# A change to a kernel

A Trainium2 kernel in Tile for eight cores. Each change is traced through the code before it is run; then its result is given, and at the end why.

## The inputs

From the reference program:

~~~python
kernel_name = 'mk_adj_preln_d4_adj_r2_d3ea9e'
~~~

The reference program's inputs, by name, type and shape, before any split over the cores:

~~~text
x: bfloat16 [8, 1024, 256]
adj: bfloat16 [8, 1024, 1024]
L0_gnn_Wq_w: bfloat16 [256, 256]
L0_gnn_Wq_b: bfloat16 [256]
L0_gnn_Wk_w: bfloat16 [256, 256]
L0_gnn_Wk_b: bfloat16 [256]
L0_gnn_Wv_w: bfloat16 [256, 256]
L0_gnn_Wv_b: bfloat16 [256]
L1_gnn_w: bfloat16 [256, 256]
L2_gnn_W: bfloat16 [256, 512]
L3_gnn_Wv: bfloat16 [256, 256]
L3_gnn_bv: bfloat16 [256]
L3_gnn_aw: bfloat16 [512, 1]
L3_gnn_ab: bfloat16 [1]
L3_gnn_Wk: bfloat16 [3, 256, 256]
L3_gnn_bk: bfloat16 [3, 256]
~~~

## The kernel

This version passes the check below.

~~~python
from concourse import mybir
from concourse.masks import make_identity
from concourse.libnrt import (
    PhysicalAddress,
    get_dma_mask_from_physical,
    logical_to_physical_core_id,
)
BF = mybir.dt.bfloat16
F32 = mybir.dt.float32
ALU = mybir.AluOpType
ACT = mybir.ActivationFunctionType
P = 128
NC = 8
D = 256
LN_EPS = 1e-5
SHARD = ("core_a", "core_b", "hbm")
def input_shard_spec():
    return {"x": (SHARD, None, None), "adj": (SHARD, None, None)}
def kernel(tc, ins, outs):
    nc = tc.nc
    out = outs[0]
    x, adj = ins["x"], ins["adj"]
    with (
        tc.sbuf_pool(name="sb", bufs=1) as sb,
        tc.sbuf_pool(name="wk", bufs=3) as wk,
        tc.psum_pool(name="ps", bufs=1) as ps,
        nc.allow_low_precision("bf16 matmul operands"),
        nc.allow_non_contiguous_dma("bias columns"),
    ):
        def mmtile(name):
            return ps.tile([P, 512], F32, name=name, tag="mm", bufs=4)
        def mmtile_bf(name):
            return ps.tile([P, 1024], BF, name=name, tag="mm", bufs=4)
        def acctile(name, w=512):
            return ps.tile([P, w], F32, name=name, tag="acc", bufs=4)
        V, S, G, T, SY = nc.vector, nc.scalar, nc.gpsimd, nc.tensor, nc.sync
        S.preload_act_table_set("natural_log_exp_and_others")
        order = tc.manual_schedule()
        order.__enter__()
        xin = [sb.tile([P, 2, D], BF, name=f"xin{g}") for g in range(4)]
        xr = x[0].rearrange("(c p) d -> p c d", p=P)
        wq = sb.tile([P, 2, D], BF, name="wq")
        wkk = sb.tile([P, 2, D], BF, name="wkk")
        bkc = sb.tile([P, 2], BF, name="bkc")
        bqc = sb.tile([P, 2], BF, name="bqc")
        adjn = [[sb.tile([P, 4, D], BF, name=f"adjn{half}{q}") for q in range(4)] for half in range(2)]
        wv = sb.tile([P, 2, D], BF, name="wv")
        bvb = sb.tile([P, D], BF, name="bvb")
        def load_adj(half, q):
            SY.dma_start(out=adjn[half][q][:], in_=adj[0, half * 512:(half + 1) * 512, q * D:(q + 1) * D].rearrange("(k p) m -> p k m", p=P))
        S.dma_start(out=wq[:], in_=ins["L0_gnn_Wq_w"][:].rearrange("(o p) d -> p o d", p=P))
        S.dma_start(out=bqc[:], in_=ins["L0_gnn_Wq_b"][:].rearrange("(o p) -> p o", p=P))
        S.dma_start(out=bkc[:], in_=ins["L0_gnn_Wk_b"][:].rearrange("(o p) -> p o", p=P))
        for g in range(4):
            SY.dma_start(out=xin[g][:], in_=xr[:, 2 * g:2 * g + 2, :])
            if g == 1:
                SY.dma_start(out=wkk[:], in_=ins["L0_gnn_Wk_w"][:].rearrange("(o p) d -> p o d", p=P))
        load_adj(0, 0)
        load_adj(0, 1)
        SY.dma_start(out=wv[:], in_=ins["L0_gnn_Wv_w"][:].rearrange("(o p) d -> p o d", p=P))
        load_adj(0, 2)
        load_adj(0, 3)
        SY.dma_start(out=bvb[:], in_=ins["L0_gnn_Wv_b"][:].unsqueeze(0).to_broadcast([P, D]))
        for q in range(4):
            load_adj(1, q)
        ident = sb.tile([P, P], BF, name="ident")
        make_identity(nc, ident[:])
        w1 = sb.tile([P, 2, D], BF, name="w1")
        SY.dma_start(out=w1[:], in_=ins["L1_gnn_w"][:].rearrange("(f p) o -> p f o", p=P))
        w2 = sb.tile([P, 2, 512], BF, name="w2")
        SY.dma_start(out=w2[:], in_=ins["L2_gnn_W"][:].rearrange("(o p) f -> p o f", p=P))
        wk3 = sb.tile([P, 3, 2, D], BF, name="wk3")
        SY.dma_start(out=wk3[:].rearrange("p k f o -> p (k f) o"), in_=ins["L3_gnn_Wk"][:].rearrange("k (f p) o -> p (k f) o", p=P))
        u = sb.tile([P, 2, 2], F32, name="u")
        ub = sb.tile([P, 2], F32, name="ub")
        ubs = sb.tile([P, 2], F32, name="ubs")
        ush = sb.tile([P, 2, 3], BF, name="ush")
        u2b = sb.tile([P, 2, P], BF, name="u2b")
        bks = sb.tile([P, D], F32, name="bks")
        wv3 = sb.tile([P, 2, D], BF, name="wv3")
        awb = sb.tile([P, 512], BF, name="awb")
        bv3b = sb.tile([P, D], BF, name="bv3b")
        abb = sb.tile([P, 1], BF, name="abb")
        bk3 = sb.tile([P, 3, D], BF, name="bk3")
        G.dma_start(out=wv3[:], in_=ins["L3_gnn_Wv"][:].rearrange("(f p) o -> p f o", p=P))
        G.dma_start(out=awb[:], in_=ins["L3_gnn_aw"][:, :].rearrange("a b -> b a").to_broadcast([P, 512]))
        G.dma_start(out=bv3b[:], in_=ins["L3_gnn_bv"][:].unsqueeze(0).to_broadcast([P, D]))
        G.dma_start(out=abb[:], in_=ins["L3_gnn_ab"][:].unsqueeze(0).to_broadcast([P, 1]))
        for k in range(3):
            G.dma_start(out=bk3[:, k], in_=ins["L3_gnn_bk"][k:k + 1].to_broadcast([P, D]))
        epsc = sb.tile([P, 1], F32, name="epsc")
        V.memset(epsc[:], LN_EPS)
        ones = sb.tile([P, P], BF, name="ones")
        V.memset(ones[:], 1.0)
        vaug = sb.tile([P, NC, 257], BF, name="vaug")
        V.memset(vaug[:, :, 256:257], 1.0)
        g2 = sb.tile([P, NC, 257], BF, name="g2")
        V.memset(g2[:, :, 256:257], 1.0)
        wtile = sb.tile([P, 512], BF, name="wtile")
        V.memset(wtile[:], 1.0)
        def stats(xa, c0, tag):
            st = wk.tile([P, 2, 6], F32, name=f"st{tag}", tag="st")
            mv = wk.tile([P, 2, 2], F32, name=f"mv{tag}", tag="mv")
            for k in range(2):
                V.bn_stats(out=st[:, k, :], in_=xa[:, c0 + k, :])
            for k in range(2):
                V.bn_aggr(out=mv[:, k, :], in_=st[:, k, :])
            return mv
        def rsqrt(mv, tag):
            rstd = wk.tile([P, 2], F32, name=f"rstd{tag}", tag="rstd")
            lnv = wk.tile([P, 2], F32, name=f"lnv{tag}", tag="lnv")
            S.activation(out=lnv[:], in_=mv[:, :, 1], func=ACT.Ln, bias=epsc[:], scale=1.0)
            S.activation(out=rstd[:], in_=lnv[:], func=ACT.Exp, scale=-0.5)
            return rstd
        def norm(xa, c0, h, tag, dve=False, alldve=False):
            mv = stats(xa, c0, tag)
            yield
            if alldve:
                rstd = rsqrt(mv, tag)
                yield
                for k in range(2):
                    V.tensor_scalar(out=h[:, c0 + k, :], in0=xa[:, c0 + k, :], scalar1=mv[:, k, 0:1], scalar2=rstd[:, k:k + 1], op0=ALU.subtract, op1=ALU.mult)
                yield
                return
            nm = wk.tile([P, 2], F32, name=f"nm{tag}", tag="nm")
            G.tensor_scalar(out=nm[:], in0=mv[:, :, 0], scalar1=-1.0, scalar2=None, op0=ALU.mult)
            rstd = rsqrt(mv, tag)
            nmr = wk.tile([P, 2], F32, name=f"nmr{tag}", tag="nmr")
            G.tensor_tensor(out=nmr[:], in0=nm[:], in1=rstd[:], op=ALU.mult)
            yield
            if dve:
                V.tensor_scalar(out=h[:, c0 + 1, :], in0=xa[:, c0 + 1, :], scalar1=mv[:, 1, 0:1], scalar2=rstd[:, 1:2], op0=ALU.subtract, op1=ALU.mult)
            for k in range(1 if dve else 2):
                S.activation(out=h[:, c0 + k, :], in_=xa[:, c0 + k, :], func=ACT.Relu, bias=nmr[:, k:k + 1], scale=rstd[:, k:k + 1])
            yield
        h0 = sb.tile([P, NC, D], BF, name="h0", tag="h", bufs=2)
        h0T = [sb.tile([P, 2, 512], BF, name=f"h0T{g}", tag=f"hT{g}", bufs=2) for g in range(2)]
        def norm0(c0, late=False):
            g, b = c0 // 2, 0
            mv = stats(xin[g], b, f"a{c0}")
            if late:
                yield
            rstd = rsqrt(mv, f"a{c0}")
            yield
            yield [V.tensor_scalar(out=h0[:, c0 + k, :], in0=xin[g][:, b + k, :], scalar1=mv[:, k, 0:1], scalar2=rstd[:, k:k + 1], op0=ALU.subtract, op1=ALU.mult) for k in range(2)]
        def tr(h, c0, n, name):
            pt = mmtile_bf(name)
            for d in range(2):
                for k in range(n):
                    T.transpose(out=pt[:, (d * n + k) * P:(d * n + k + 1) * P], in_=h[:, c0 + k, d * P:(d + 1) * P], identity=ident[:])
            return pt[:, 0:2 * n * P].rearrange("p (d n) -> p d n", d=2)
        mt = sb.tile([P, 2, D], BF, name="mt")
        qk = sb.tile([P, 2], BF, name="qk")
        wvt = sb.tile([P, 2, D], BF, name="wvt")
        kb = sb.tile([P, 2], F32, name="kb")
        kpT = sb.tile([P, 2, 1024], BF, name="kpT")
        tk = sb.tile([P, NC], F32, name="tk")
        x0b = sb.tile([P, NC, D], F32, name="x0b", tag="xa")
        x1 = sb.tile([P, NC, D], F32, name="x1", tag="xb")
        h1 = sb.tile([P, NC, D], BF, name="h1", tag="h", bufs=2)
        adjT = [[sb.tile([P, 2, 512], BF, name=f"adjT{half}_{q}") for q in range(4)] for half in range(2)]
        def aT(mc, half):
            return adjT[half][mc // 2][:, mc % 2, :]
        def tr_adj(half, q, eng, acc=False):
            pa = ps.tile([P, 1024], BF, name=f"pa{half}{q}", tag="acc", bufs=4) if acc else mmtile_bf(f"pa{half}{q}")
            for m in range(2):
                for k in range(4):
                    T.transpose(out=pa[:, m * 512 + k * P:m * 512 + (k + 1) * P], in_=adjn[half][q][:, k, m * P:(m + 1) * P], identity=ident[:])
            src = pa[:].rearrange("p (m n) -> p m n", m=2)
            if eng == "later":
                return lambda: S.copy(out=adjT[half][q][:], in_=src)
            if eng == "v":
                V.tensor_copy(out=adjT[half][q][:], in_=src)
            else:
                S.copy(out=adjT[half][q][:], in_=src)
        def kprime(half, eng, between=None):
            pkp = {}
            for i in range(2):
                pkp[i] = mmtile(f"pkp{half}{i}")
            for d in range(2):
                for i in range(2):
                    T.matmul(pkp[i][:], lhsT=mt[:, d, i * P:(i + 1) * P], rhs=h0T[half][:, d, :], start=(d == 0), stop=(d == 1))
            if between:
                between()
            for i in range(2):
                dst = kpT[:, i, half * 512:(half + 1) * 512]
                if eng[i] == "v":
                    V.tensor_scalar(out=dst, in0=pkp[i][:], scalar1=kb[:, i:i + 1], scalar2=None, op0=ALU.add)
                else:
                    S.activation(out=dst, in_=pkp[i][:], func=ACT.Identity, bias=kb[:, i:i + 1], scale=1.0)
        def keybias(half):
            pq = mmtile(f"pq{half}")
            for c in range(4):
                for d in range(2):
                    cc = half * 4 + c
                    T.matmul(pq[:, c:c + 1], lhsT=h0T[half][:, d, c * P:(c + 1) * P], rhs=qk[:, d:d + 1], start=(d == 0), stop=(d == 1))
            V.tensor_copy(out=tk[:, half * 4:half * 4 + 4], in_=pq[:, 0:4])
        def values(pr, eng):
            pv = mmtile(f"pv{pr}")
            for k in range(2):
                c = 2 * pr + k
                for d in range(2):
                    T.matmul(pv[:, k * 256:(k + 1) * 256], lhsT=h0T[c // 4][:, d, (c % 4) * P:(c % 4 + 1) * P], rhs=wvt[:, d, :], start=(d == 0), stop=(d == 1))
            src = pv[:].rearrange("p (c d) -> p c d", c=2)
            if eng == "v":
                V.tensor_copy(out=vaug[:, 2 * pr:2 * pr + 2, 0:256], in_=src)
            else:
                S.copy(out=vaug[:, 2 * pr:2 * pr + 2, 0:256], in_=src)
        deg = sb.tile([P, NC], F32, name="deg")
        part = [sb.tile([P, 4, D], F32, name=f"dsum{g}") for g in range(2)]
        def deg_g(half):
            a = adjn[half]
            G.tensor_tensor(out=part[half][:], in0=a[0][:], in1=a[1][:], op=ALU.add)
            for q in (2, 3):
                G.tensor_tensor(out=part[half][:], in0=part[half][:], in1=a[q][:], op=ALU.add)
        rdeg = sb.tile([P, NC], F32, name="rdeg")
        rdb = sb.tile([P, 1024], F32, name="rdb")
        dg = [sb.tile([P, P], BF, name=f"dg{c}") for c in range(NC)]
        prd = {}
        def degs(half):
            sl = slice(4 * half, 4 * half + 4)
            V.tensor_reduce(out=deg[:, sl], in_=part[half][:], op=ALU.add, axis=mybir.AxisListType.X)
            V.tensor_scalar(out=rdeg[:, sl], in0=deg[:, sl], scalar1=1e-6, scalar2=None, op0=ALU.max)
            V.reciprocal(out=rdeg[:, sl], in_=rdeg[:, sl])
        def diag(c, eng):
            if eng == "g":
                G.tensor_scalar(out=dg[c][:], in0=ident[:], scalar1=rdeg[:, c:c + 1], scalar2=None, op0=ALU.mult)
            else:
                S.activation(out=dg[c][:], in_=ident[:], func=ACT.Copy, scale=rdeg[:, c:c + 1])
        def degb_mm(half):
            prd[half] = mmtile(f"prd{half}")
            for k in range(4):
                T.matmul(prd[half][:, k * P:(k + 1) * P], lhsT=ones[:], rhs=dg[4 * half + k][:], start=True, stop=True)
        def degb_ev(half):
            V.tensor_copy(out=rdb[:, half * 512:(half + 1) * 512], in_=prd[half][:])
        wT = {}
        po = {}
        def score(half, k, late=False):
            pst = mmtile(f"ps{half}{k}")
            for d in range(2):
                T.matmul(pst[:], lhsT=kpT[:, d, k * P:(k + 1) * P], rhs=h0T[half][:, d, :], start=(d == 0), stop=(d == 1))
            ex = wk.tile([P, 512], BF, name=f"ex{half}{k}", tag="ex")
            S.activation(out=ex[:], in_=pst[:], func=ACT.Exp, bias=tk[:, k:k + 1], scale=1.0)
            def weigh():
                w = wk.tile([P, 512], BF, name=f"w{half}{k}", tag="w", bufs=6)
                V.tensor_tensor(out=w[:], in0=ex[:], in1=aT(k, half), op=ALU.mult)
                wT[half, k] = w
            return weigh if late else weigh()
        def pv_mm(half, i, k):
            if (half, i) not in po:
                po[half, i] = acctile(f"po{half}{i}", 257)
            T.matmul(po[half, i][:], lhsT=wT[half, k][:, i * P:(i + 1) * P], rhs=vaug[:, k, :], start=(k == 0), stop=(k == NC - 1))
        def pv(half, k):
            for i in range(4):
                pv_mm(half, i, k)
        rs0 = {}
        def epi0a(half, i):
            c = half * 4 + i
            rs0[c] = wk.tile([P, 1], F32, name=f"rs{c}", tag="rs", bufs=4)
            V.reciprocal(out=rs0[c][:], in_=po[half, i][:, 256:257])
        def epi0b(half, i):
            c = half * 4 + i
            V.scalar_tensor_tensor(out=x1[:, c, :], in0=po[half, i][:, 0:256], scalar=rs0[c][:], in1=x0b[:, c, :], op0=ALU.mult, op1=ALU.add)
        upr = [sb.tile([P, D], BF, name=f"upr{i}") for i in range(6)]
        def uprod(i):
            src, a = ((wv3[:, 0, :], wv3[:, 1, :], bv3b[:])[i // 2], i % 2)
            dst = ub[:, a:a + 1] if i >= 4 else u[:, i // 2, a:a + 1]
            V.scalar_tensor_tensor(out=upr[i][:], in0=src, scalar=1.0, in1=awb[:, a * 256:(a + 1) * 256], op0=ALU.mult, op1=ALU.mult, accum_out=dst)
        def ufin():
            V.tensor_tensor(out=ub[:, 1:2], in0=ub[:, 1:2], in1=abb[:], op=ALU.add)
            V.tensor_copy(out=ush[:, :, 0], in_=u[:, :, 0])
            V.tensor_tensor(out=ub[:, 1:2], in0=ub[:, 1:2], in1=ub[:, 0:1], op=ALU.add)
            V.tensor_scalar(out=ush[:, :, 1], in0=u[:, :, 0], scalar1=0.2, scalar2=None, op0=ALU.mult)
            V.tensor_scalar(out=ush[:, :, 2], in0=u[:, :, 1], scalar1=-0.2, scalar2=None, op0=ALU.mult)
            V.tensor_scalar(out=ubs[:, 0:1], in0=ub[:, 1:2], scalar1=0.8, scalar2=None, op0=ALU.mult)
            V.tensor_scalar(out=ubs[:, 1:2], in0=ub[:, 1:2], scalar1=-0.2, scalar2=-27.631021, op0=ALU.mult, op1=ALU.add)
            for f in range(2):
                V.tensor_scalar(out=u2b[:, f, :], in0=ones[:], scalar1=u[:, f, 1:2], scalar2=None, op0=ALU.mult)
        def h0_tr(half):
            pts = [ps.tile([P, 1024], BF, name=f"pt{half}{d}", tag="acc", bufs=4) for d in range(2)]
            for d in range(2):
                for k in range(4):
                    T.transpose(out=pts[d][:, k * P:(k + 1) * P], in_=h0[:, 4 * half + k, d * P:(d + 1) * P], identity=ident[:])
            V.tensor_scalar(out=h0T[half][:, 0, :], in0=pts[0][:, 0:512], scalar1=0.0, scalar2=None, op0=ALU.max)
            S.activation(out=h0T[half][:, 1, :], in_=pts[1][:, 0:512], func=ACT.Relu)
        n0, n2 = norm0(0), norm0(2)
        next(n0)
        next(n2)
        warm = mmtile("warm")
        for i in range(7):
            T.matmul(warm[:], lhsT=ones[:], rhs=wtile[:], start=True, stop=True)
        for i in range(2):
            pm = mmtile(f"pm{i}")
            for o in range(2):
                T.matmul(pm[:, 0:256], lhsT=wkk[:, o, i * P:(i + 1) * P], rhs=wq[:, o, :], start=(o == 0), stop=(o == 1))
            S.copy(out=mt[:, i, :], in_=pm[:, 0:256])
        pk = mmtile("pk")
        def biascols():
            for i in range(2):
                for o in range(2):
                    T.matmul(pk[:, i:i + 1], lhsT=wq[:, o, i * P:(i + 1) * P], rhs=bkc[:, o:o + 1], start=(o == 0), stop=(o == 1))
                for o in range(2):
                    T.matmul(pk[:, 2 + i:3 + i], lhsT=wkk[:, o, i * P:(i + 1) * P], rhs=bqc[:, o:o + 1], start=(o == 0), stop=(o == 1))
            S.copy(out=kb[:], in_=pk[:, 0:2])
            S.copy(out=qk[:], in_=pk[:, 2:4])
        next(n0)
        next(n2)
        h0_tr(0)
        n4 = norm0(4)
        next(n4)
        n6 = norm0(6, late=True)
        next(n6)
        biascols()
        kprime(0, "sv")
        ta = tr_adj(0, 0, "later", acc=True)
        keybias(0)
        next(n6)
        ta()
        next(n4)
        next(n6)
        tr_adj(0, 1, "v", acc=True)
        w00 = score(0, 0, late=True)
        w01 = score(0, 1, late=True)
        pvw = mmtile_bf("pvw")
        for o in range(2):
            for d in range(2):
                T.transpose(out=pvw[:, d * 256 + o * P:d * 256 + (o + 1) * P], in_=wv[:, o, d * P:(d + 1) * P], identity=ident[:])
        V.tensor_copy(out=wvt[:], in_=pvw[:, 0:512].rearrange("p (d o) -> p d o", d=2))
        h0_tr(1)
        w00()
        w01()
        score(0, 2)
        for c in range(NC):
            G.tensor_tensor(out=x0b[:, c, :], in0=xin[c // 2][:, c % 2, :], in1=bvb[:], op=ALU.add)
        G.tensor_tensor(out=bks[:], in0=bk3[:, 0, :], in1=bk3[:, 1, :], op=ALU.add)
        G.tensor_tensor(out=bks[:], in0=bks[:], in1=bk3[:, 2, :], op=ALU.add)
        values(0, "v")
        tr_adj(0, 2, "s", acc=True)
        kprime(1, "vs")
        values(1, "v")
        score(0, 3)
        deg_g(0)
        deg_g(1)
        pv(0, 0)
        keybias(1)
        tr_adj(0, 3, "v")
        pv(0, 1)
        score(0, 4)
        values(2, "v")
        pv(0, 2)
        score(0, 5)
        uprod(0)
        uprod(1)
        pv(0, 3)
        values(3, "s")
        score(0, 6)
        uprod(2)
        uprod(3)
        pv(0, 4)
        score(0, 7)
        uprod(4)
        uprod(5)
        tr_adj(1, 0, "s")
        score(1, 0)
        def last(half):
            for i in range(4):
                for k in range(5, NC):
                    pv_mm(half, i, k)
                epi0a(half, i)
                if i:
                    epi0b(half, i - 1)
                if half and i == 2:
                    next(nb4)
            epi0b(half, 3)
        last(0)
        tr_adj(1, 1, "s")
        score(1, 1)
        score(1, 2)
        tr_adj(1, 2, "v")
        pv(1, 0)
        nb0 = norm(x1, 0, h1, "b0")
        nb2 = norm(x1, 2, h1, "b2")
        nb4 = norm(x1, 4, h1, "b4")
        nb6 = norm(x1, 6, h1, "b6")
        next(nb0)
        score(1, 3)
        pv(1, 1)
        next(nb0)
        tr_adj(1, 3, "v")
        score(1, 4)
        pv(1, 2)
        next(nb2)
        score(1, 5)
        pv(1, 3)
        score(1, 6)
        score(1, 7)
        pv(1, 4)
        next(nb2)
        next(nb0)
        next(nb2)
        w2t = sb.tile([P, 4, D], BF, name="w2t")
        pw2 = mmtile_bf("pw2")
        for f in range(4):
            for o in range(2):
                T.transpose(out=pw2[:, f * 256 + o * P:f * 256 + (o + 1) * P], in_=w2[:, o, f * P:(f + 1) * P], identity=ident[:])
        last(1)
        next(nb4)
        next(nb6)
        next(nb4)
        next(nb6)
        next(nb6)
        S.copy(out=w2t[:], in_=pw2[:].rearrange("p (f o) -> p f o", f=4))
        def agg(acc, h, half, mcs):
            for mc in mcs:
                for f in range(2):
                    T.matmul(acc[half][f][:], lhsT=h[:, mc, f * P:(f + 1) * P], rhs=aT(mc, half), start=(mc == 0), stop=(mc == NC - 1))
        x2 = sb.tile([P, NC, D], F32, name="x2", tag="xa")
        h2 = sb.tile([P, NC, D], BF, name="h2", tag="h", bufs=2)
        acc = [[acctile(f"ag1{half}{f}") for f in range(2)] for half in range(2)]
        ags = {}
        def ev1(half, eng="ss"):
            ag = wk.tile([P, 2, 512], BF, name=f"ag1s{half}", tag="ag", bufs=2)
            for f in range(2):
                (S.copy if eng[f] == "s" else V.tensor_copy)(out=ag[:, f, :], in_=acc[half][f][:])
            for q in range(2):
                ags[half, q] = ag[:, :, q * 256:(q + 1) * 256]
        def ev1p(half, q):
            ag = wk.tile([P, 2, 256], BF, name=f"ag1p{half}{q}", tag=f"agp{q}", bufs=1)
            for f in range(2):
                S.copy(out=ag[:, f, :], in_=acc[half][f][:, q * 256:(q + 1) * 256])
            ags[half, q] = ag
        nn = {}
        def out1(half, pr):
            ag = ags[half, pr]
            pw = mmtile(f"pw1{half}{pr}")
            for k in range(2):
                for f in range(2):
                    T.matmul(pw[:, k * 256:(k + 1) * 256], lhsT=ag[:, f, k * P:(k + 1) * P], rhs=w1[:, f, :], start=(f == 0), stop=(f == 1))
            c0 = half * 4 + pr * 2
            V.tensor_tensor(out=x2[:, c0:c0 + 2, :], in0=pw[:].rearrange("p (c d) -> p c d", c=2), in1=x1[:, c0:c0 + 2, :], op=ALU.add)
            nn[c0] = norm(x2, c0, h2, f"c{c0}")
            next(nn[c0])
        agg(acc, h1, 0, range(0, 4))
        agg(acc, h1, 1, range(0, 4))
        degs(0)
        degs(1)
        for c in range(4):
            diag(c, "g")
        agg(acc, h1, 0, range(4, 8))
        ev1(0, "sv")
        for c in range(4, 8):
            diag(c, "s")
        agg(acc, h1, 1, range(4, 6))
        out1(0, 0)
        out1(0, 1)
        agg(acc, h1, 1, range(6, 8))
        ev1p(1, 0)
        next(nn[0])
        ev1p(1, 1)
        next(nn[0])
        degb_mm(0)
        degb_mm(1)
        out1(1, 0)
        next(nn[2])
        next(nn[2])
        out1(1, 1)
        x3 = sb.tile([P, NC, D], F32, name="x3", tag="xb")
        h3 = sb.tile([P, NC, D], BF, name="h3", tag="h", bufs=2)
        h2T = [sb.tile([P, 2, 512], BF, name=f"h2T{g}", tag=f"hT{g}", bufs=2) for g in range(2)]
        acc = [[acctile(f"ag2{half}{f}") for f in range(2)] for half in range(2)]
        pw = {}
        ag2 = {}
        def ev2(half):
            ag = wk.tile([P, 2, 512], BF, name=f"ag2s{half}", tag="ag", bufs=2)
            for f in range(2):
                V.tensor_tensor(out=ag[:, f, :], in0=acc[half][f][:], in1=rdb[:, half * 512:(half + 1) * 512], op=ALU.mult)
            for q in range(2):
                ag2[2 * half + q] = ag[:, :, q * 256:(q + 1) * 256]
        def ev2p(half):
            for q in range(2):
                ag = wk.tile([P, 2, 256], BF, name=f"ag2p{half}{q}", tag=f"agp{q}", bufs=1)
                sl = slice(q * 256, (q + 1) * 256)
                for f in range(2):
                    V.tensor_tensor(out=ag[:, f, :], in0=acc[half][f][:, sl], in1=rdb[:, half * 512 + q * 256:half * 512 + (q + 1) * 256], op=ALU.mult)
                ag2[2 * half + q] = ag
        def self2(p):
            pw[p] = mmtile(f"pw2{p}")
            for k in range(2):
                cc = 2 * p + k
                for f in range(2):
                    T.matmul(pw[p][:, k * 256:(k + 1) * 256], lhsT=h2T[cc // 4][:, f, (cc % 4) * P:(cc % 4 + 1) * P], rhs=w2t[:, f, :], start=(k == 0 and f == 0), stop=False, skip_group_check=True)
        def out2(p):
            for k in range(2):
                for f in range(2):
                    T.matmul(pw[p][:, k * 256:(k + 1) * 256], lhsT=ag2[p][:, f, k * P:(k + 1) * P], rhs=w2t[:, 2 + f, :], start=False, stop=(f == 1), skip_group_check=True)
            c0 = 2 * p
            V.scalar_tensor_tensor(out=x3[:, c0:c0 + 2, :], in0=pw[p][:].rearrange("p (c d) -> p c d", c=2), scalar=0.0, in1=x2[:, c0:c0 + 2, :], op0=ALU.max, op1=ALU.add)
            nn[c0] = norm(x3, c0, h3, f"d{c0}", dve=p == 2, alldve=p == 3)
            if p < 3:
                next(nn[c0])
        def h2_tr(half):
            src = tr(h2, 4 * half, 4, f"ph2{half}")
            (S.copy if half else V.tensor_copy)(out=h2T[half][:], in_=src)
        next(nn[4])
        agg(acc, h2, 0, range(0, 2))
        agg(acc, h2, 1, range(0, 2))
        h2_tr(0)
        next(nn[4])
        next(nn[6])
        agg(acc, h2, 0, range(2, 4))
        agg(acc, h2, 1, range(2, 4))
        next(nn[6])
        degb_ev(0)
        degb_ev(1)
        ufin()
        agg(acc, h2, 0, range(4, 8))
        ev2(0)
        h3T = [sb.tile([P, 2, 256], BF, name=f"h3T{p}") for p in range(4)]
        gB = sb.tile([P, 1024], BF, name="gB")
        ec = [sb.tile([P, 4, 2], F32, name=f"ec{g}") for g in range(2)]
        epi = [sb.tile([P, 4], F32, name=f"epi{g}") for g in range(2)]
        z1 = sb.tile([P, NC, D], F32, name="z1", tag="xa")
        rsx = sb.tile([P, NC], F32, name="rsx")
        y = sb.tile([P, NC, D], BF, name="y")
        alT = [[sb.tile([P, 512], BF, name=f"al{half}_{j}") for j in range(NC)] for half in range(2)]
        def h3_tr(p, eng="s"):
            src = tr(h3, 2 * p, 2, f"ph3{p}")
            if eng == "s":
                S.activation(out=h3T[p][:], in_=src, func=ACT.Relu)
            else:
                V.tensor_scalar(out=h3T[p][:], in0=src, scalar1=0.0, scalar2=None, op0=ALU.max)
        def rowfac(half):
            pg = mmtile(f"pg{half}")
            for k in range(2):
                for f in range(2):
                    T.matmul(pg[:, k * 256:(k + 1) * 256], lhsT=u2b[:, f, :], rhs=h3T[2 * half + k][:, f, :], start=(f == 0), stop=(f == 1))
            return lambda: S.activation(out=gB[:, half * 512:(half + 1) * 512], in_=pg[:], func=ACT.Exp, bias=ubs[:, 0:1], scale=0.8)
        def colfac(half):
            psc = ps.tile([P, 4, 3], F32, name=f"psc{half}", tag="mm", bufs=4)
            for c in range(4):
                cc = half * 4 + c
                for f in range(2):
                    T.matmul(psc[:, c, :], lhsT=h3T[cc // 2][:, f, (cc % 2) * P:(cc % 2 + 1) * P], rhs=ush[:, f, :], start=(f == 0), stop=(f == 1))
            def fin():
                S.activation(out=ec[half][:], in_=psc[:, :, 0:2], func=ACT.Exp)
                S.activation(out=epi[half][:], in_=psc[:, :, 2], func=ACT.Exp, bias=ubs[:, 1:2])
            return fin
        act_t = {}
        nec = sb.tile([P, 4], F32, name="nec")
        def act_thresholds(half, js):
            for j in js:
                e = ec[j // 4][:, j % 4, :]
                t = act_t[half, j] = wk.tile([P, 512], BF, name=f"ta{half}{j}", tag="ex")
                r = wk.tile([P, 512], F32, name=f"tr{half}{j}", tag="ag", bufs=2)
                S.activation(out=r[:], in_=gB[:, half * 512:(half + 1) * 512], func=ACT.Relu, bias=nec[:, j % 4:j % 4 + 1], scale=e[:, 0:1])
                S.activation(out=t[:], in_=r[:], func=ACT.Identity, bias=e[:, 1:2], scale=1.0)
        def alphas(todo):
            ts = []
            for n in range(len(todo) + 1):
                if n < len(todo):
                    half, j, eng = todo[n]
                    e = ec[j // 4][:, j % 4, :]
                    if (half, j) in act_t:
                        t = act_t[half, j]
                    else:
                        t = wk.tile([P, 512], BF, name=f"t{half}{j}", tag="w", bufs=6)
                        V.tensor_scalar(out=t[:], in0=gB[:, half * 512:(half + 1) * 512], scalar1=e[:, 0:1], scalar2=e[:, 1:2], op0=ALU.mult, op1=ALU.max)
                    ts.append(t)
                    if eng == "g":
                        G.tensor_tensor(out=alT[half][j][:], in0=t[:], in1=aT(j, half), op=ALU.mult)
                if n and todo[n - 1][2] == "v":
                    half, j, eng = todo[n - 1]
                    V.tensor_tensor(out=alT[half][j][:], in0=ts[n - 1][:], in1=aT(j, half), op=ALU.mult)
        pzs = {}
        def zprod(c):
            pz = acctile(f"pz{c}") if c < 4 else mmtile(f"pz{c}")
            for k in range(2):
                for f in range(2):
                    T.matmul(pz[:, k * 256:(k + 1) * 256], lhsT=h3T[c // 2][:, f, (c % 2) * P:(c % 2 + 1) * P], rhs=wk3[:, 2 - k, f, :], start=(f == 0), stop=(f == 1))
            pzs[c] = pz
        def zg(c):
            S.copy(out=g2[:, c, 0:256], in_=pzs[c][:, 0:256])
        def zz(c):
            S.copy(out=z1[:, c, :], in_=pzs[c][:, 256:512])
        def zev(c):
            zg(c)
            zz(c)
        pt1 = {}
        def hop1(c, js, n=257):
            if c not in pt1:
                pt1[c] = mmtile(f"pt1{c}")[:, 0:257] if c in (4, 5) else acctile(f"pt1{c}", 257)
            for j in js:
                T.matmul(pt1[c][:, 0:n], lhsT=alT[c // 4][j][:, (c % 4) * P:(c % 4 + 1) * P], rhs=g2[:, j, 0:n], start=(j == 1), stop=(j == (6 if c < 4 else 7)))
        def ysum(c):
            V.tensor_tensor(out=rsx[:, c:c + 1], in0=prs[:, 0:1] if c == 7 else pt1[c][:, 256:257], in1=epi[c // 4][:, c % 4:c % 4 + 1], op=ALU.add)
        def yrec(c, n=1):
            V.reciprocal(out=rsx[:, c:c + n], in_=rsx[:, c:c + n])
        def yrow_b(c):
            V.scalar_tensor_tensor(out=y[:, c, :], in0=pt1[c][:, 0:256], scalar=rsx[:, c:c + 1], in1=z1[:, c, :], op0=ALU.mult, op1=ALU.add)
        self2(0)
        h2_tr(1)
        out2(0)
        self2(1)
        out2(1)
        next(nn[0])
        next(nn[0])
        agg(acc, h2, 1, range(4, 8))
        ev2p(1)
        next(nn[2])
        next(nn[2])
        self2(2)
        self2(3)
        out2(2)
        h3_tr(0)
        out2(3)
        h3_tr(1)
        next(nn[4])
        zprod(0)
        zg(0)
        next(nn[4])
        next(nn[6])
        rowfac(0)()
        zprod(1)
        zprod(2)
        next(nn[6])
        h3_tr(2, "v")
        colfac(0)()
        zz(0)
        zev(1)
        zprod(3)
        zprod(4)
        next(nn[6])
        alphas([(0, 0, "g"), (0, 1, "v"), (0, 2, "g"), (0, 3, "v")])
        h3_tr(3)
        zev(4)
        zprod(5)
        zev(2)
        colfac(1)()
        rb = rowfac(1)
        zev(3)
        rb()
        zev(5)
        S.mul(out=nec[:], in_=ec[1][:, :, 1], mul=-1.0)
        zprod(6)
        alphas([(0, 4, "g"), (0, 5, "v"), (0, 6, "g"), (0, 7, "v"), (1, 0, "g")])
        zg(6)
        for c in range(4):
            hop1(c, [1, 0])
        for j in (3, 2, 5, 7, 4, 6):
            for c in range(4):
                hop1(c, [j])
            if j == 3:
                zprod(7)
                zg(7)
        act_thresholds(1, (6, 7))
        zz(6)
        zz(7)
        alphas([(1, j, "g" if j in (2, 4) else "v") for j in range(1, 8)])
        z0 = {}
        pzl = {}
        def zlast(c):
            pz = mmtile(f"pzz{c}")
            for f in range(2):
                T.matmul(pz[:, 0:256], lhsT=h3T[c // 2][:, f, (c % 2) * P:(c % 2 + 1) * P], rhs=wk3[:, 0, f, :], start=(f == 0), stop=(f == 1))
            pzl[c] = pz
        zlast(0)
        js1 = (1, 0, 3, 2, 5, 4, 6, 7)
        for c in range(4, 7):
            hop1(c, js1)
        prs = mmtile("prs")
        for j in js1:
            T.matmul(prs[:, 0:1], lhsT=alT[1][j][:, 384:512], rhs=g2[:, j, 256:257], start=(j == 1), stop=(j == 7))
        hop1(7, js1, 256)
        for c in range(4):
            ysum(c)
        yrec(0, 4)
        for c in range(3):
            yrow_b(c)
        ysum(4)
        yrow_b(3)
        yrec(4)
        ysum(5)
        yrow_b(4)
        yrec(5)
        yrow_b(5)
        ysum(6)
        ysum(7)
        yrec(6, 2)
        yrow_b(6)
        yrow_b(7)
        outc = [sb.tile([P, D], BF, name=f"outc{c}") for c in range(NC)]
        land = [sb.tile([P, 8, D], BF, name=f"land{c}") for c in range(NC)]
        def zlast_ev(c):
            z0[c] = wk.tile([P, D], F32, name=f"z0{c}", tag="z0")
            V.tensor_tensor(out=z0[c][:], in0=pzl[c][:, 0:256], in1=bks[:], op=ALU.add)
        zlast_ev(0)
        for c in range(NC):
            pt2 = acctile(f"pt2{c}", 256)
            for j in range(NC):
                T.matmul(pt2[:], lhsT=alT[c // 4][j][:, (c % 4) * P:(c % 4 + 1) * P], rhs=y[:, j, :], start=(j == 0), stop=(j == NC - 1))
            if c + 1 < NC:
                zlast(c + 1)
            hh = wk.tile([P, D], F32, name=f"hh{c}", tag="hh")
            V.scalar_tensor_tensor(out=hh[:], in0=pt2[:], scalar=rsx[:, c:c + 1], in1=z0[c][:], op0=ALU.mult, op1=ALU.add)
            V.scalar_tensor_tensor(out=outc[c][:], in0=hh[:], scalar=0.0, in1=x3[:, c, :], op0=ALU.max, op1=ALU.add)
            if c + 1 < NC:
                zlast_ev(c + 1)
        for c in range(NC):
            S.dma_start(out=out[0, c * P:(c + 1) * P, :], in_=outc[c][:])
        order.__exit__(None, None, None)
        with tc.collective(replica_groups=[list(range(8))], shared_outs=[l[:] for l in land], sems=NC) as cc:
            for arm in tc.SwitchCoreId([mybir.EngineType.Pool, mybir.EngineType.SP]):
                r = arm.logical % 8
                def phys(rank, arm=arm, r=r):
                    return logical_to_physical_core_id(arm.logical - r + rank, arm.node_id_4, trn_type="TRN2")
                root = phys(0)
                if r == 0:
                    cc.wait_entry_barrier(synchronizes=[l[:] for l in land])
                    inc = sum(bin(get_dma_mask_from_physical(phys(s), root)).count("1") for s in range(1, 8))
                    for c in range(NC):
                        cc.wait_inc(cc.sems[c], inc, acquire=[land[c][:]])
                        SY.dma_start(out=out[1:8, c * P:(c + 1) * P, :].rearrange("r p d -> p r d"), in_=land[c][:, 1:8, :])
                else:
                    pa = PhysicalAddress.from_phys(root, node_id=arm.node_id_4)
                    mask = get_dma_mask_from_physical(arm.pa.phys, root)
                    for c in range(NC):
                        cc.remote_dma(land[c][:, r, :], outc[c][:], remote_sem=cc.sems[c], pid=pa.pnc, routing_id=pa.rid, dma_engine_mask=mask)
~~~

## The check

Each version is built for the chip and then run in the instruction-level simulator with its race detector on. The run must end, and the outputs must be finite and agree with the reference within bounds. A version can fail by a data race, a semaphore race, a deadlock, NaN or inf, wrong values, a read of memory that it has not written, or a refusal by the build. The simulator fills memory that was never written with NaN and refuses most reads of bytes that still belong to an earlier tile. Tile gives a tile its slot at its first write; tiles of one tag take their slots in the order in which the code first writes them, while other ready work may be reordered; a deadlock over slots is found when the kernel is built. The race detector takes semaphore waits and drains, with what follows from them, as order. Queue order serves between TensorE's matmuls and transposes, except in the row-tile case below; on another engine it does not order a compute instruction's write after an earlier compute instruction's read, whatever the distance. It also counts as data races, when nothing orders them, two engines on one PSUM bank and 32-partition quadrant, reads included; two matmuls from different row tiles of one tiling mode into one bank and quadrant; and two Pool instructions in which different Q7 cores both read or both write the same 16 partitions, the cores being counted from each operand's start partition. A wait on an engine's compute instruction covers its earlier compute instructions. Most reads of SBUF or PSUM bytes last written under another tensor's name are refused, padding included.

## Change 1, to the kernel above

~~~diff
--- before.py
+++ after.py
@@ -548,12 +548,15 @@
         act_t = {}
         nec = sb.tile([P, 4], F32, name="nec")
         def act_thresholds(half, js):
+            rt = {}
             for j in js:
-                e = ec[j // 4][:, j % 4, :]
+                r = rt[j] = wk.tile([P, 512], F32, name=f"tr{half}{j}", tag="ag", bufs=2)
+                S.activation(out=r[:], in_=gB[:, half * 512:(half + 1) * 512], func=ACT.Relu, bias=nec[:, j % 4:j % 4 + 1], scale=ec[j // 4][:, j % 4, 0:1])
+                if j == js[0]:
+                    zg(7)
+            for j in js:
                 t = act_t[half, j] = wk.tile([P, 512], BF, name=f"ta{half}{j}", tag="ex")
-                r = wk.tile([P, 512], F32, name=f"tr{half}{j}", tag="ag", bufs=2)
-                S.activation(out=r[:], in_=gB[:, half * 512:(half + 1) * 512], func=ACT.Relu, bias=nec[:, j % 4:j % 4 + 1], scale=e[:, 0:1])
-                S.activation(out=t[:], in_=r[:], func=ACT.Identity, bias=e[:, 1:2], scale=1.0)
+                S.activation(out=t[:], in_=rt[j][:], func=ACT.Identity, bias=ec[j // 4][:, j % 4, 1:2], scale=1.0)
         def alphas(todo):
             ts = []
             for n in range(len(todo) + 1):
@@ -651,7 +654,6 @@
                 hop1(c, [j])
             if j == 3:
                 zprod(7)
-                zg(7)
         act_thresholds(1, (6, 7))
         zz(6)
         zz(7)
~~~

### Trace

1. The diff, in order.
 - Hunk 1 rewrites `act_thresholds`. It now has two loops: first Relu into `r` (tag "ag", bufs 2, F32 [P,512]) kept in `rt`, then Identity into `t` (tag "ex", BF [P,512]). Inside the first loop, after the first `j`, it calls `zg(7)`, which is `S.copy(out=g2[:, 7, 0:256], in_=pzs[7][:, 0:256])`.
 - Hunk 2 removes `zg(7)` from the `if j == 3` branch of the half-0 hop loop and leaves `zprod(7)` there.

2. Hunk 1, tag "ag". Earlier tiles of the tag are `ag1s0` from `ev1(0, "sv")` and `ag2s0` from `ev2(0)`, each [P,2,512] BF, 2048 bytes per partition. The new pair `tr16`, `tr17` is 512 x 4 = 2048 bytes each, so the slot size holds. Do both live tiles fit? Two slots, two tiles. The last readers of `ag1s0` are the `out1(0, *)` matmuls, and of `ag2s0` the `out2(0)` and `out2(1)` matmuls, all issued long before. No third "ag" tile follows, so no cycle arises.

3. Tag "ex", wk default bufs 3. `ta16` and `ta17` follow the sixteen `ex` score tiles. Those were last read by the weigh multiplies on `V`, far earlier. Each has a free slot. They are read later in `alphas([(1, j, ...)])` through `act_t`. This part closes.

4. Operands of the new activations: `gB[:, 512:1024]` is written by `rb()`, `nec` by `S.mul`, and `ec[1]` by `colfac(1)()`, all earlier in code. For j = 6 and 7, `ec[1][:, 2, 0:1]` and `ec[1][:, 3, 0:1]` are [P,1] F32 pointers in SBUF. These are the same values as before the change. Relu reads `r` only after its write, since the second loop follows the first.

5. The copy `zg(7)` itself reads `pzs[7]`, set by `zprod(7)` at j == 3, so the dictionary entry exists. The PSUM tile is still live, because `zz(7)` reads it later anyway. The "mm" slot is therefore not held longer than it was.

6. The removed block: who reads `g2[:, 7, 0:256]`, and when? The loop is `for j in (3, 2, 5, 7, 4, 6): for c in range(4): hop1(c, [j])`. Each `hop1` issues `T.matmul(pt1[c][:, 0:n], lhsT=..., rhs=g2[:, j, 0:n], ...)` with n = 257.
 - First trip, j = 3: rhs is `g2[:, 3, 0:257]`, written by `zev(3)`; then `zprod(7)` runs, now without a copy.
 - j = 2 and 5: rhs chunks from `zev(2)` and `zev(5)`, written.
 - Middle trip, j = 7: four matmuls (c = 0..3) read `g2[:, 7, 0:257]`.
 - j = 4 and 6: chunks from `zev(4)` and `zg(6)`, written.
 After the loop, `act_thresholds(1, (6, 7))` issues the Relu and only then `zg(7)`.

7. Is anything else writing `g2[:, 7, 0:256]` before the j = 7 trip? Writers of `g2` are `V.memset(g2[:, :, 256:257], 1.0)`, which covers column 256 only, and `zg(c)`. The earlier calls are `zg(0)`, `zev(1)`, `zev(4)`, `zev(2)`, `zev(3)`, `zev(5)` and `zg(6)`. None covers chunk 7. So 256 columns of bf16 in chunk 7 have no writer ahead of the read.

8. Could Tile make the matmul wait for the later copy? Its dependencies follow traced accesses: the matmul is traced first, so the copy becomes a write after a read and waits for the matmul. No semaphore race or deadlock follows; the order is simply the wrong way round, on every schedule.

9. What do those bytes hold? `g2` is a single tile in `sb` (bufs 1) under its own name, so no earlier tile of its tag used the slot. The bytes are never written, and the simulator holds NaN there. The four j = 7 matmuls would add NaN into `pt1[0..3]` columns 0 to 255, then `y`. The half-1 hops (c = 4..7) come after the copy and are sound.

10. Weighing: slots, operands and PSUM lifetimes in hunk 1 hold. The fault in hunk 2 is certain: `hop1(c, [7])` for c = 0..3 consumes `g2[:, 7, 0:256]` before its only writer. It is met first as a read of never-written memory; NaN in `y` would be its consequence. The forecast is a failure by an unwritten read, with NaN the nearest alternative label.

Verdict before the run: it reads memory that it has not written, or goes out of bounds (chance of passing: 3 in 100).

### Result

The version read memory that it had not written, or went out of bounds.

~~~text
concourse.bass_interp.WorkerFailure: Worker process crashed during simulation: 1 (exit code 1), 2 (exit code 1), 3 (exit code 1), 4 (exit code 1), 5 (exit code 1), 6 (exit code 1), 7 (exit code 1), 8 (exit code 1)
Worker 1 raised RuntimeError: Attempt to read data for sbuf tensor g2_177 (id: 42) accessed memory that's partially uninitialized
(The other workers' errors are in this exception's `raised`, and on stderr.)
~~~

## Trying a fix

Step 6 found this fault: Worker 1's `g2_177` (id: 42) is `g2`, partially uninitialized because columns 0 to 255 of chunk 7 are unwritten at the first `hop1(c, [7])`. Calling `act_thresholds` after `zprod(7)` supplies the copy in time and keeps it between the Relus.

~~~diff
--- before.py
+++ after.py
@@ -655,5 +655,5 @@
             if j == 3:
                 zprod(7)
-        act_thresholds(1, (6, 7))
+                act_thresholds(1, (6, 7))
         zz(6)
         zz(7)
~~~

The copy into `g2[:, 7, 0:256]` now precedes the j = 7 matmuls in code, so they wait for it. The Relus and Identities also come earlier, but `gB`, `nec` and `ec[1]` are written before the loop, and the old readers of the "ag" and "ex" slots were issued earlier. No tile is added and the order within each tag is unchanged. A slot cycle or a hidden second fault is a small risk. Chance of passing: 94 in 100.

The patched version passed the check.

The run confirms that the read of `g2` is now served and that no second fault lay behind it; the patched version was not run on a chip. The patch cures the fault and keeps the split Relu and Identity loops with the copy after the first Relu. It gives up having the helper behind the half-0 hops: the j = 7 matmuls now wait for a copy queued behind a Relu. Moving `zg(7)` out of the helper and back under `if j == 3:` would be another place to mend.

## Why change 1 failed

Tile derives its dependencies from the order of accesses as traced, so a read gets its data only from writes traced before it. That a version can fail by a read of memory that it has not written comes from the check's text. Before the change, `zg(7)` stood after `zprod(7)` under `if j == 3:`, at the end of the first trip, with the trips j = 2 and j = 5 between it and the j = 7 trip. A chip would be harmed too: by the code's order, the matmuls would multiply whatever bytes SBUF held there.

The trace in hindsight. The forecast was right. Steps 6 and 7 decided it, and they hold. The recount agrees: eight `g2` chunks, with 0 to 6 copied by `zg` or `zev` before the half-0 loop reads them, sixteen `ex` tiles, and 2048 bytes for both kinds of "ag" tile. Step 4 has a slip: it says that Relu reads `r`, but Relu writes `r` and the Identity in the second loop reads it; the forecast does not rest on this. The result settles the doubt in step 10 between a refused read and NaN: the simulator refused the read before any NaN was reported. Step 8's dependency direction rests on traced order, and both results are consistent with it: the patched version passed once the copy was traced ahead of the j = 7 trip.

To carry over. When a copy is moved into a helper that is called later, list every read of the copied slice between the old place and the new call, running the loop's index order by hand; a constant column set by a memset does not cover the rest of the slice.
